# A change to a kernel

A Trainium2 kernel in raw Bass. Each change is traced through the code before it is run; then its result is given, and at the end why.

## The inputs

From the reference program:

~~~python
kernel_name = 'mk_gnn_preln_d2_gnn_r8_59b4fa'
~~~

The reference program's inputs, by name, type and shape:

~~~text
x: float32 [6250, 128]
src: int32 [106250]
dst: int32 [106250]
edge_type_16: int32 [106250]
L0_gnn_W1: float32 [128, 128]
L0_gnn_b1: float32 [128]
L0_gnn_W2: float32 [128, 128]
L0_gnn_b2: float32 [128]
L1_gnn_edge_emb_W: float32 [16, 32]
L1_gnn_msg_W: float32 [128, 160]
L1_gnn_msg_b: float32 [128]
L1_gnn_upd_W: float32 [128, 128]
L1_gnn_upd_b: float32 [128]
L1_gnn_ln_g: float32 [128]
L1_gnn_ln_b: float32 [128]
~~~

## The kernel

This version passes the check below. Parts that the changes do not touch are left out, as marked.

~~~python
import concourse.bass as bass
from concourse import mybir
from contextlib import ExitStack
P = 128
C = 8
GE = C * P
GROUPS_STEP = 4
STEPS_MAIN = 13
BLOCK_C = GROUPS_STEP * C
GROUPS = 2 * STEPS_MAIN * GROUPS_STEP
def gnn_program(nc, N, x, src, dst, first_dst, etype_cols, etype, W1T, b1, W2T, b2, embT, msgWT, msg_b,
                updWT, upd_b, ln_g, ln_b, out):
    fp32 = mybir.dt.float32
    fp16 = mybir.dt.float16
# ... lines 15 to 19 left out
    F = x.shape[1]
    TILES = x.shape[0] // P
    SPILL = 3
    BUCKETS = TILES + SPILL
    ETD, TYPES = embT.shape
    LAYERS = 3
    B = STEPS_MAIN
    FIRST_GROUP = B * GROUPS_STEP
    BLOCK_COLS = (B + 1) * BLOCK_C
    WIN_G, WIN_B = P, 2 * P
    WINDOWS = TILES + 1
    COLS = WINDOWS * P + P
    UNITS = []
    while sum(map(len, UNITS)) < BUCKETS:
        at = sum(map(len, UNITS))
        UNITS.append(range(at, at + (7 if len(UNITS) < 4 else 6)))
    U, J = len(UNITS), 7
    R = 13
    assert sum(map(len, UNITS)) == BUCKETS == 4 * R and U % 2 == 0
    assert N + WIN_G <= COLS and N - 1 + WIN_B <= COLS
    HALVES = ((0, 4), (4, 3))
    STEP = 7
    STEPS = TILES // STEP
    EPS = 1e-5
    K3 = 3
    ctx = ExitStack()
    with ctx:
        def sb(name, shape, dt=fp32):
            return ctx.enter_context(nc.sbuf_tensor(name, shape, dt))
        def sem(name):
            return ctx.enter_context(nc.semaphore(name))
        def sems(name, n):
            return [sem(f"{name}{k}") for k in range(n)]
        tab = [nc.dram_tensor(f"table{k}", (TILES * P, F if k == 2 else K3 * F), fp32 if k == 2 else bf16,
                              kind="Internal").ap() for k in range(LAYERS)]
        tab_v = [t.rearrange("(t p) f -> p t f", p=P) for t in tab]
        src_tab = nc.dram_tensor("src_tab", (B + 1, BUCKETS, P), bf16, kind="Internal").ap()
        type_tab = nc.dram_tensor("type_tab", (B + 1, BUCKETS, P), bf16, kind="Internal").ap()
# ... lines 58 to 62 left out
        src_all = sb("src_all", [P, (GROUPS + 2) * C], i32)
        dst_all = sb("dst_all", [P, GROUPS * C], i32)
        base_all = sb("base_all", [P, GROUPS], i32)
        rel = sb("rel", [P, GROUPS * C])
        far = sb("far", [P, GROUPS * C])
        tile_no = sb("tile_no", [P, BLOCK_COLS], fp16)
# ... lines 69 to 75 stand in the diff
        far_w = sb("far_w", [P, C])
        fb_idx_cols = sb("fb_idx_cols", [P, C], i32)
# ... lines 78 to 85 stand in the diff
        third = sb("third", [P, 1])
        masks = sb("masks", [P, K3])
        ones = sb("ones", [P, P])
        ones_b = sb("ones_b", [P, P], bf16)
        ident = sb("ident", [P, P])
        below = sb("below", [P, P], fp16)
# ... lines 92 to 98 left out
        bias_in = sb("bias_in", [K3, 4, F])
        bias_parts = sb("bias_parts", [K3, 4, F], bf16)
        bias_masks = sb("bias_masks", [K3, K3])
# ... lines 102 to 104 left out
        type_p = sb("type_p", [P, K3, F], bf16)
        type_rows = sb("type_rows", [P, F], bf16)
        idx = [sb(f"idx{s}", [P, C], i32) for s in range(2)]
        rows = [sb(f"rows{s}", [P, C, K3 * F], bf16) for s in range(2)]
# ... lines 109 to 111 left out
        hot_b = [h[:, :, :].rearrange("p c f -> p (c f)").bitcast(bf16)[:, 0:GE].rearrange("p (c f) -> p c f", f=P)
                 for h in hot]
        src_in = [sb(f"src_in{s}", [P, J * P], bf16) for s in range(2)]
        src_hot = [sb(f"src_hot{s}", [P, J * P], bf16) for s in range(2)]
# ... lines 116 to 119 left out
        htab = sb("htab", [P, TILES, K3 * F], bf16)
# ... lines 121 to 128 left out
        def carve(region, at, shape, dt, size):
# ... lines 130 to 132 left out
            a = region[0:shape[0], at // 4:(at + n * size + 3) // 4]
# ... lines 134 to 136 left out
            return a, at + (n * size + 3) // 4 * 4
        def carver(region):
            at = [0]
            def take(shape, dt=fp32, size=4):
                a, at[0] = carve(region, at[0], shape, dt, size)
                return a
            return take
        region_a = sb("region_a", [P, 6300])
        take = carver(region_a)
# ... lines 146 to 153 stand in the diff
        rslot = [take([P, n, F]) for _, n in HALVES]
        oslot = [take([P, n, F]) for _, n in HALVES]
        has_in = [take([K3, n * P], bf16, 2) for _, n in HALVES]
        rinv = [take([P, n * P]) for _, n in HALVES]
        region_b = sb("region_b", [P, 7500])
        take = carver(region_b)
        BC, T = BLOCK_C, TILES
        in_tile = take([P, T, BC], fp16, 2)
        seen = take([P, T, BC], fp16, 2)
        prod = take([P, T, BC], fp16, 2)
        scan_mask = take([P, T, BC], fp16, 2)
        coded = take([P, 2 * BUCKETS, BC], fp16, 2)
        slot_hot = take([P, BC, P], fp16, 2)
# ... lines 167 to 173 stand in the diff
        bias_f = [take([K3, 4, F]) for _ in range(2)]
        bias_p = [take([K3, 4, F], bf16, 2) for _ in range(K3)]
        take = carver(region_b)
        types_in = [take([P, GE], i32) for _ in range(2)]
        types_hot = [take([P, GE], bf16, 2) for _ in range(2)]
        btypes_in = [take([P, J * P], bf16, 2) for _ in range(2)]
        btypes_hot = [take([P, J * P], bf16, 2) for _ in range(2)]
        tile_cols = sb("tile_cols", [P, T], fp16)
        banks = ctx.enter_context(nc.psum_tensor("banks", [P, 8, 512], fp32))
        sum_ps = [banks[:, 0, 2 * s * P:(2 * s + 1) * P] for s in range(2)]
        cnt_ps = [banks[:, 0, (2 * s + 1) * P:(2 * s + 2) * P] for s in range(2)]
        bsum_ps = banks[:, 1, 0:WIN_B]
        bcnt_ps = banks[:, 2, 0:WIN_B]
        before_ps = banks[:, 3, 0:T]
        table_ps = banks[:, 3, 64:64 + 2 * BUCKETS]
        code_T_ps = banks[0:BUCKETS, 3, 256:512]
        pick_ps = [banks[:, 4 + k, 0:K3 * F] for k in range(4)]
        type_ps = banks[:, 2:4, :].rearrange("p b (c f) -> p (b c) f", f=F)
        message_ps = [banks[:, 4 + 2 * s:6 + 2 * s, :].rearrange("p b (t f) -> p (b t) f", f=F) for s in range(2)]
# ... lines 193 to 207 left out
        hot_ready = sems("hot_ready", 4)
# ... lines 209 to 216 left out
        src_loaded = sems("src_loaded", U)
        src_hot_ready = sem("src_hot_ready")
        dst_hot_ready = sem("dst_hot_ready")
        unit_picked = sem("unit_picked")
# ... lines 221 to 226 stand in the diff
        coded_ready = sem("coded_ready")
        table_done = sem("table_done")
        code_f_ready = sem("code_f_ready")
        code_T_done = sem("code_T_done")
# ... lines 231 to 259 left out
        z_ready = sems("z_ready", 2)
        scaled = sems("scaled", 2)
        out_ready = sems("out_ready", 2)
        stored = sems("stored", 2)
# ... lines 264 to 270 stand in the diff
            if peel:
                step(0, True)
            with eng.Fori(1 if peel else 0, n) as i:
                step(i, False)
        class Steps:
            def __init__(self, eng):
                self.eng, self.base, self.n = eng, 0, 0
            def done(self, ins):
                ins.then_inc(dve_step, 1)
                self.n += 1
            def wait(self):
                self.eng.wait_ge(dve_step, self.base + self.n)
# ... lines 283 to 290 left out
        class Count:
            def __init__(self, eng, layer, b, first, own=()):
                self.eng, self.layer, self.b, self.first = eng, layer, b, first
                self.K = b + layer * B
# ... lines 295 to 305 left out
            def unit(self, u, last_step=False, since=0):
                return self(U, u + 1 - (U if last_step else 0) - since * B * U)
# ... lines 308 to 319 left out
        part = lambda k: slice(k * F, (k + 1) * F)
# ... lines 321 to 325 left out
        def _(sp):
            sp.dma_start(src_all[:, 0:GROUPS * C], src).then_inc(edges_in, 16)
            sp.dma_start(src_all[:, GROUPS * C:], src[:, FIRST_GROUP * C:(FIRST_GROUP + 2) * C]).then_inc(edges_in, 16)
# ... lines 329 to 332 left out
            for to, w in ((w1, W1T), (w2, W2T), (wm, msgWT[0:F, :]), (wt, msgWT[F:F + ETD, :]), (wu, updWT)):
                sp.dma_start(to[:, :], w).then_inc(weights_in, 16)
            for k in range(P // TYPES):
                sp.dma_start(emb[:, k, :], embT).then_inc(weights_in, 16)
            for k, b in enumerate((b1, b2, msg_b, upd_b)):
                sp.dma_start(bias_in[:, k, :], b.partition_broadcast(K3)).then_inc(weights_in, 16)
# ... lines 339 to 345 left out
            def load_types(to, g, done):
                sp.dma_start(to, etype[bass.ds(g, 1), 0:1, :].rearrange("a r e -> (a r) e").broadcast_to([P, GE]))\
                    .then_inc(done, 16)
            def store_table(i, layer):
                for h in range(2):
# ... lines 351 to 354 left out
                    sp.dma_start(tab_v[layer][:, tiles(i, h), :], oslot[h] if layer == 2 else htab[:, tiles(i, h), :])\
                        .then_inc(stored[h], 16)
            def load_rinv(i, layer, first=False):
                for h, (_, n) in enumerate(HALVES):
                    if not first:
                        sp.wait_ge(mean_ready[h], i * 2 + layer * 2 * STEPS if layer < 2 else i + 4 * STEPS)
                    sp.dma_start(rinv[h], one_row(rinv_tab)[:, nodes(i, h)].broadcast_to([P, n * P])).then_inc(rinv_loaded[h], 16)
            def load_all_rinv(layer):
                sp.wait_ge(added[4], (layer + 1) * B)
                loop(sp, STEPS, lambda i, first: load_rinv(i, layer, first), peel=True)
            def load_unit(layer, b, u):
                slots = len(UNITS[u]) * P
                for k, (tab_, to) in enumerate(((src_tab, src_in), (type_tab, btypes_in))):
                    if k == 0 or layer == 2:
                        sp.dma_start(to[u % 2][:, 0:slots],
                                     tab_[bass.ds(b, 1), UNITS[u][0]:UNITS[u][-1] + 1, :].rearrange("a t s -> a (t s)")
                                     .broadcast_to([P, slots])).then_inc(src_loaded[u], 16)
            store_codes(0, 1)
            loop(sp, STEPS, lambda i, first: store_table(i, 0))
            for layer in range(LAYERS):
                def step(b, first):
                    c = Count(sp, layer, b, first, [(32, 32)] if layer == 0 else [])
                    for u in range(U):
                        if layer == 0:
                            sp.wait_ge(code_T_stored, c(32, 32))
                        if u >= 2 or not first or layer == 0:
                            if not (c.none and u < 2):
                                sp.wait_ge(src_hot_ready, c.unit(u - 2))
# ... lines 383 to 393 left out
                if layer < 2:
                    for u in range(2):
                        sp.wait_ge(src_hot_ready, (layer + 1) * B * U + u - 1)
# ... lines 397 to 416 left out
            with sp.If(sp.value_load(flag[0:1, 0:1], min_val=0, max_val=P) > 0):
                sp.wait_ge(added[4], LAYERS * B)
# ... lines 419 to 422 left out
                loop(sp, GROUPS, fb_step, peel=True)
# ... lines 424 to 431 left out
            sp.wait_ge(code_T_stored, 32 * (B + 1))
        @block.gpsimd
        def _(pool):
            def iota(to, pattern, base, mult):
                nc.gpsimd.iota(to, pattern, base=base, channel_multiplier=mult,
                               allow_small_or_imprecise_dtypes=True).then_inc(consts, 1)
# ... lines 438 to 444 stand in the diff
            iota(part_i[:, 0:1], [[0, 1]], 0, 1)
            nc.gpsimd.memset(ones_b[:, :], 1.0).then_inc(consts, 1)
            nc.gpsimd.memset(eps[:, :], EPS).then_inc(consts, 1)
            nc.gpsimd.memset(ones[:, :], 1.0).then_inc(consts, 1)
# ... lines 449 to 455 left out
            def clear_sums(layer):
                for i in range(STEPS):
                    for h, (t0, n) in enumerate(HALVES):
# ... lines 459 to 462 left out
            def table_complete(layer):
                for h in range(2):
                    pool.wait_ge(stored[h], 16 * STEPS * (layer + 1))
            def gather(layer, to, cols, done):
                for c in range(C):
                    nc.gpsimd.indirect_dma_start(
                        out=to[:, c, :], out_offset=None, in_=tab[layer],
                        in_offset=bass.IndirectOffsetOnAxis(ap=cols[:, c:c + 1], axis=0)).then_inc(done, 16)
            nc.gpsimd.memset(agg[:, :], 0.0).then_inc(sums_cleared, 1)
            for layer in range(LAYERS):
                to = rows_f if layer == 2 else rows
                def step(b, first):
                    c = Count(pool, layer, b, first)
                    for gi in range(GROUPS_STEP):
# ... lines 477 to 505 left out
        def _(act):
            def normalise(i, h, to, func, inp, k):
                t0, n = HALVES[h]
                for j in range(n):
                    t = bass.ds(i * STEP + (t0 + j), 1)
                    last = nc.scalar.activation(to[h][:, j:j + 1, :], inp(j, t), func,
# ... lines 512 to 517 left out
            def first_parts(i, h, layer, what, value):
                what.then_inc(h_ready[h], 1)
                act.wait_ge(h_ready[h], i * 2 + (layer * 2 * STEPS + 1))
                nc.scalar.activation(htab[:, tiles(i, h), part(0)], value[h], ACT.Copy).then_inc(h_ready[h], 1)
            def second_parts(i, layer):
                for h in range(2):
                    act.wait_ge(rest_h[h], i + (layer * STEPS + 1))
                    nc.scalar.activation(htab[:, tiles(i, h), part(1)], rslot[h], ACT.Copy).then_inc(second_h[h], 1)
# ... lines 526 to 534 left out
            act.wait_ge(consts, CONSTS)
            make_std(1)
            def first_rows(i, first, last):
                for h in range(2):
                    first_parts(i, h, 0, normalise(i, h, hslot, ACT.Relu, x_tiles, 0), hslot)
            table_steps(0, first_rows)
            for layer in range(LAYERS):
                def step(b, first):
                    c = Count(act, layer, b, first, [(U, k - 2 * B * U) for k in range(-1, U + 1)] if layer == 2
                              else [(BUCKETS // R, k) for k in range(BUCKETS // R + 1)])
                    for u in range(U):
                        if layer < 2:
                            for j, t in enumerate(UNITS[u]):
                                act.wait_ge(pick_done[t % R], c.bucket(t))
                                nc.scalar.activation(picked[u % 2][:, j, :], pick_ps[t % 4], ACT.Copy)\
                                    .then_inc(pick_read[t % R], 1)
                            continue
                        act.wait_ge(unit_picked, c.unit(u, since=2))
# ... lines 553 to 560 stand in the diff
                            nc.scalar.activation(rows_f[gi % 2], rows_f[gi % 2], ACT.Relu).then_inc(msgs_ready[gi], 1)
                loop(act, B, step, peel=layer != 1)
                if layer == 2:
                    act.wait_ge(far_known, 1)
                    with act.If(act.value_load(flag[0:1, 0:1], min_val=0, max_val=P) > 0):
                        def fb_step(g, first):
                            act.wait_ge(fb_pre, g + 1)
                            nc.scalar.activation(rows_f[0], rows_f[0], ACT.Relu).then_inc(fb_msgs, 1)
                        loop(act, GROUPS, fb_step)
                def layer0_rows(i, first, last):
                    for h in range(2):
                        act.wait_ge(post_done[h], i + 1)
                        first_parts(i, h, 1, nc.scalar.activation(hslot[h], post_ps[h][:, 0:HALVES[h][1], :], ACT.Relu),
                                    hslot)
                def layer1_h(i, first):
                    for h in range(2):
                        if not first:
                            act.wait_ge(tr_done[h], i)
                        normalise(i, h, hslot, ACT.Relu, x_tiles, 1).then_inc(z_ready[h], 1)
                def layer1_rows(i, first, last):
                    if not last:
                        layer1_h(i + 1, False)
                    for h in range(2):
                        act.wait_ge(y_done[h], i + 1)
                        if not first:
                            act.wait_ge(stored[h], i * 16 + 16 * 2 * STEPS)
                        first_parts(i, h, 2, nc.scalar.activation(oslot[h], post_ps[h][:, 0:HALVES[h][1], :], ACT.Copy),
# ... lines 588 to 594 left out
            act.wait_ge(added[4], LAYERS * B)
            def input_again(i, first):
                for h in range(2):
                    if not first:
                        act.wait_ge(post_read[h], i + STEPS)
                    normalise(i, h, hslot, ACT.Relu, x_tiles, 1).then_inc(h_ready[h], 1)
# ... lines 601 to 609 left out
        def _(pe):
            def mm(to, left, right, start=True, stop=True):
                return nc.tensor.matmul(to, left, right, start=start, stop=stop)
            pe.wait_ge(weights_in, WEIGHT_LOADS)
            pe.wait_ge(consts, CONSTS)
            mm(setup_ps[:, 0:F], emb[:, :, :].rearrange("e k t -> e (k t)"), wt[:, :]).then_inc(setup_done, 1)
            def window_sum(layer, s):
                for c in range(C):
                    if layer == 2:
                        last = mm(sum_ps[s], rows_f[s][:, c, :], hot[s][:, c, :], c == 0, c == C - 1)
                        continue
                    for k in range(K3):
                        last = mm(sum_ps[s], rows[s][:, c, part(k)], hot_b[s][:, c, :],
                                  (c, k) == (0, 0), (c, k) == (C - 1, K3 - 1))
                return last
            def window_count(s):
                for c in range(C):
                    mm(cnt_ps[s], ones_b[:, :], hot_b[s][:, c, :], c == 0, c == C - 1)
            def type_rows_of_group(s):
                for c in range(C):
                    last = mm(type_ps[:, c, :], types_hot[s][:, c * P:(c + 1) * P], type_rows[:, :])
                return last
            def sort_before(n, before):
# ... lines 633 to 635 left out
                for c in range(BLOCK_C):
                    last = mm(before_ps, below[:, :], in_tile[:, :, c], c == 0, c == BLOCK_C - 1)
                last.then_inc(before_done, 1)
            def sort_table(n):
                pe.wait_ge(coded_ready, n)
                for c in range(BLOCK_C):
                    last = mm(table_ps, slot_hot[:, c, :], coded[:, :, c], c == 0, c == BLOCK_C - 1)
                last.then_inc(table_done, 1)
            def sort_turn(n):
                pe.wait_ge(consts, CONSTS)
                pe.wait_ge(code_f_ready, n)
                for k in range(2):
                    last = nc.tensor.transpose(code_T_ps[:, k * P:(k + 1) * P], code_f[:, k, :], ident[:, :])
                last.then_inc(code_T_done, 1)
            def pick(layer, c, u, j):
                t, slots = UNITS[u][j], slice(j * P, (j + 1) * P)
                left = src_hot[u % 2][:, slots]
                tile = t if t < TILES else bass.ds(c.first_tile + (t - TILES), 1)
                if layer < 2:
                    return mm(pick_ps[t % 4], left, htab[:, tile, :])
                to = message_ps[u % 2][:, j, :]
                for k in range(K3):
                    mm(to, left, htab[:, tile, part(k)], k == 0, False)
                return mm(to, btypes_hot[u % 2][:, slots], type_rows[:, :], False, True)
            def slot_sum(layer, u, j):
# ... lines 661 to 672 stand in the diff
            sort_turn(1)
            far_n = None
            for layer in range(LAYERS):
                def unit(c, u):
                    if u < U:
                        pe.wait_ge(src_hot_ready, c.unit(u))
                    if u > 0:
                        pe.wait_ge(dst_hot_ready, c.unit(u - 1))
                    if u == 1 and not c.none:
                        pe.wait_ge(added[4], c.before())
                        if layer == 0:
                            pe.wait_ge(counted[4], c.before())
# ... lines 685 to 691 stand in the diff
                        if u > 0:
                            pe.wait_ge(messages_ready, c.unit(u - 1, since=2))
                            for j in range(len(UNITS[u - 1])):
                                last = slot_sum(layer, u - 1, j)
                            last.then_inc(unit_summed, 1)
                        return
                    for j in range(J):
                        if u < U and j < len(UNITS[u]):
                            t = UNITS[u][j]
                            if t >= 4 or not c.none:
                                pe.wait_ge(pick_read[(t - 4) % R], c.bucket(t - 4))
                            pick(layer, c, u, j).then_inc(pick_done[t % R], 1)
                        if u > 0 and j < len(UNITS[u - 1]):
                            t = UNITS[u - 1][j]
                            pe.wait_ge(pick_read[t % R], c.bucket(t))
                            last = slot_sum(layer, u - 1, j)
                    if u > 0:
                        last.then_inc(unit_summed, 1)
                def step(b, first):
                    c = Count(pe, layer, b, first, [
                        [(1, 2), (16 * C, 16 * C)] + [(BUCKETS // R, k) for k in range(BUCKETS // R + 1)],
                        [(16 * C, 16 * C)] + [(BUCKETS // R, k) for k in range(BUCKETS // R + 1)],
                        [(U, k - 2 * B * U) for k in range(-1, U + 1)]][layer])
                    c.first_tile = pe.value_load(first_tile[0:1, bass.ds(b * GROUPS_STEP, 1)], min_val=0,
                                                 max_val=TILES - SPILL)
                    for u in range(U):
                        gi = GROUP_AFTER.index(u) if u in GROUP_AFTER else None
                        unit(c, u)
# ... lines 720 to 733 left out
                        pe.wait_ge(hot_ready[gi], c.here())
# ... lines 735 to 752 left out
                if layer == 0:
                    pe.wait_ge(far_ready, 1)
                    mm(setup_ps[0:1, F:F + 1], far_one[:, 0:1], ones[:, 0:1]).then_inc(setup_done, 1)
                    pe.wait_ge(far_known, 1)
                    far_n = pe.value_load(flag[0:1, 0:1], min_val=0, max_val=P)
                with pe.If(far_n > 0):
                    def fb_group(g, first):
# ... lines 760 to 762 left out
                        def fb_window(w, first):
                            if layer == 2:
                                pe.wait_ge(fb_msgs, g + 1)
                            else:
                                pe.wait_ge(fb_gathered, g * (16 * C) + 16 * C * (layer * GROUPS + 1))
# ... lines 768 to 773 left out
                def node_products(h, left, weight, bias, bias_left):
                    for j in range(HALVES[h][1]):
                        at = slice(j * P, (j + 1) * P)
                        mm(post_ps[h][:, j, :], left[h][:, at], weight[:, :], True, False)
                        last = mm(post_ps[h][:, j, :], bias_left(h, at), bias_parts[:, bias, :], False, True)
# ... lines 779 to 792 left out
                if layer == 1:
                    def source_part(i, first):
                        for h, (_, n) in enumerate(HALVES):
# ... lines 796 to 798 left out
                            for j in range(n):
                                last = nc.tensor.transpose(tr_ps[h][:, j * P:(j + 1) * P], hslot[h][:, j, :], ident[:, :])
                            last.then_inc(tr_done[h], 1)
                        for h in range(2):
# ... lines 803 to 805 left out
                            node_products(h, mean_T, wm, 2, lambda h, at: ones_b[0:K3, :]).then_inc(y_done[h], 1)
                    loop(pe, STEPS, source_part, peel=True)
        @block.vector
        def _(dve):
            steps = Steps(dve)
            V = nc.vector
            def chained(*instructions):
                for make in instructions:
                    steps.done(make())
                    steps.wait()
            def tile_stats(source, i, h):
                t0, n = HALVES[h]
                for j in range(n):
                    t = bass.ds(i * STEP + (t0 + j), 1)
                    last = V.bn_stats(stats[:, t, :], source[:, t, :])
                return last
            def mean_and_var():
                steps.wait()
# ... lines 824 to 826 left out
                steps.wait()
# ... lines 828 to 830 left out
                steps.wait()
# ... lines 832 to 838 left out
            def rests(i, layer, value, first=False):
                for h in range(2):
# ... lines 841 to 843 left out
                    V.tensor_tensor(rslot[h], value[h], htab[:, tiles(i, h), part(0)], ALU.subtract).then_inc(rest_h[h], 1)
# ... lines 845 to 860 left out
            def split_over_partitions(value, p0, p1, p2, f0, f1, mask, to):
                chained(lambda: V.tensor_copy(p0, value),
                        lambda: V.tensor_tensor(f0, value, p0, ALU.subtract),
                        lambda: V.tensor_copy(p1, f0),
                        lambda: V.tensor_tensor(p2, f0, p1, ALU.subtract),
# ... lines 866 to 868 left out
                return V.scalar_tensor_tensor(out=to, in0=p2, scalar=mask[:, 2:3], in1=f1, op0=ALU.mult, op1=ALU.add)
# ... lines 870 to 874 left out
            steps.done(V.tensor_tensor(per_group(rel), per_group(dst_all),
                                       base_all[:, :].unsqueeze(2).broadcast_to([P, GROUPS, C]), ALU.subtract))
# ... lines 877 to 879 left out
            block_src, block_rel = src_all[:, 0:BLOCK_COLS], rel[:, 0:BLOCK_COLS]
            chained(lambda: V.tensor_single_scalar(first_tile[:, :], base_all[:, :], 7, op=ALU.arith_shift_right),
# ... lines 882 to 889 left out
                    lambda: V.scalar_tensor_tensor(out=float_c, in0=block_rel, scalar=float(WIN_B - 1), in1=float_c,
                                                   op0=ALU.is_le, op1=ALU.mult),
                    lambda: V.scalar_tensor_tensor(out=codes[:, 1, :], in0=block_rel, scalar=1.0, in1=float_c,
                                                   op0=ALU.add, op1=ALU.mult),
# ... lines 894 to 899 stand in the diff
                    .then_inc(in_tile_ready, 1)
            def sort_scan(n):
                dve.wait_ge(in_tile_ready, n)
                steps.done(V.tensor_tensor_scan(flat(seen), flat(scan_mask), flat(in_tile), 0.0, ALU.mult, ALU.add))
            def sort_before_tiles(n):
                dve.wait_ge(before_done, n)
                steps.wait()
                chained(lambda: V.tensor_tensor(prod, seen, before_ps.unsqueeze(2).broadcast_to([P, T, BC]), ALU.add))
                steps.done(V.tensor_tensor(prod, prod, in_tile, ALU.mult))
            def sort_ranks(b):
                steps.wait()
                chained(lambda: V.tensor_reduce(out=rank1[:, bass.ds(b * BC, BC)], in_=prod.rearrange("p t c -> p c t"),
# ... lines 912 to 919 stand in the diff
                    steps.wait()
                    steps.done(V.scalar_tensor_tensor(out=spill, in0=rank, scalar=float(2 * P), in1=beyond,
                                                      op0=ALU.is_le, op1=ALU.mult))
# ... lines 923 to 929 stand in the diff
                for at, m, code, tiles_of in ((k * BUCKETS, T, split_codes[0], in_tile),
                                              (k * BUCKETS + T, SPILL, split_codes[1], in_tile[:, bass.ds(own, SPILL), :])):
# ... lines 932 to 944 stand in the diff
                V.tensor_copy(code_f, code_i[:, M:3 * M].rearrange("p (k t) -> p k t", k=2)).then_inc(code_f_ready, 1)
            def sort_turned(b, n, stored_before):
                dve.wait_ge(code_T_done, n)
                if stored_before is not None:
# ... lines 949 to 954 stand in the diff
            for i in range(STEPS):
                for h in range(2):
                    steps.done(tile_stats(xres, i, h))
            mean_and_var()
# ... lines 959 to 981 left out
            for k in range(K3):
                steps.done(V.tensor_single_scalar(masks[:, k:k + 1], third[:, :], float(k), op=ALU.is_equal))
# ... lines 984 to 987 left out
            def make_hot(layer, s, cols):
                to = hot[s][:, :, :] if layer == 2 else hot_b[s]
                return V.tensor_tensor(to, (columns if layer == 2 else columns_b)[:, :].unsqueeze(1).broadcast_to([P, C, P]),
                                       cols.unsqueeze(2).broadcast_to([P, C, P]), ALU.is_equal)
# ... lines 992 to 994 left out
            for layer in range(LAYERS):
# ... lines 996 to 1005 left out
                def group_add(gi, b, count, before):
                    dve.wait_ge(summed[gi], count)
                    window_add(gi, b * GROUPS_STEP + (FIRST_GROUP + gi), WIN_G, sum_ps[gi % 2], cnt_ps[gi % 2], before)
                def last_adds(b, count, unit):
                    group_add(3, b, count, count)
                    dve.wait_ge(unit_summed, unit)
                    window_add(4, b * GROUPS_STEP, WIN_B, bsum_ps, bcnt_ps, count)
                cleared_at = 2 if layer == 0 else 2 + layer * (2 * STEPS + 1)
                def main(b, first):
                    c = Count(dve, layer, b, first, [(16, 16), (16 * C, 16 * C)] + [
                        [(1, 2), (32, 32)] + [(BUCKETS // R, k) for k in range(BUCKETS // R + 1)],
                        [(BUCKETS // R, k) for k in range(BUCKETS // R + 1)],
                        [(32, 32 - 2 * B * 16)] + [(U, k - 2 * B * U) for k in range(-1, U + 1)]][layer])
                    def source_hot(u):
                        dve.wait_ge(src_loaded[u], c.here(16) if layer < 2 else c(32, 32 - 2 * B * 16))
                        s, m = u % 2, len(UNITS[u])
                        if layer == 2 and not (first and u < 2):
                            dve.wait_ge(unit_picked, c.unit(u - 2, since=2))
                        elif layer < 2 and not (c.none and u < 2):
                            t = UNITS[u - 2][-1] - (0 if u >= 2 else BUCKETS)
                            dve.wait_ge(pick_done[t % R], c.bucket(t))
                        if layer == 2:
                            V.tensor_scalar(btypes_hot[s][:, 0:m * P], btypes_in[s][:, 0:m * P], type_no[:, 0:1], None,
                                            ALU.is_equal)
                        V.tensor_scalar(src_hot[s][:, 0:m * P], src_in[s][:, 0:m * P], part_no[:, 0:1], None, ALU.is_equal)\
                            .then_inc(src_hot_ready, 1)
# ... lines 1032 to 1047 stand in the diff
                                dve.wait_ge(types_done[(gi + 2) % 4], b if gi < 2 else b + 1)
                            make_types_hot(gi % 2).then_inc(types_hot_ready[gi], 1)
                    def group_rows(gi):
                        g = b * GROUPS_STEP + (FIRST_GROUP + gi)
                        dve.wait_ge(gathered[gi], c.here(16 * C))
                        V.tensor_copy(idx[gi % 2][:, :], src_all[:, bass.ds((g + 2) * C, C)])\
                            .then_inc(idx_ready[(gi + 2) % 4], 1)
# ... lines 1055 to 1060 stand in the diff
                            source_hot(u + 1)
                        if u in GROUP_HOT and (layer == 2 or u > 0):
                            group_hot(GROUP_HOT.index(u))
                        destination_hot(u)
                        if u == 0 and not first:
                            last_adds(b - 1, c.before(), c.unit(U - 1, last_step=True))
                        if u == 0 and layer < 2:
                            group_hot(0)
                        if layer == 0:
# ... lines 1070 to 1077 left out
                                sort_ranks(b + 1)
                                own = sort_codes(b + 1, 0)
                            elif u == 4:
                                sort_codes(b + 1, 1, own)
                            elif u == 6:
# ... lines 1083 to 1090 stand in the diff
                                dve.wait_ge(sums_cleared, cleared_at)
                            group_add(gi, b, c.here(), None if c.none and gi == 0 else c.before() if gi == 0 else c.here())
                rows_at = GROUP_HOT if layer == 2 else GROUP_AFTER
                if layer == 0:
                    steps.loop(B, SORT_STEPS, main, peel=True)
                else:
                    loop(dve, B, main, peel=True)
                if layer == 0:
                    mask = region_b[:, 0:GROUPS * C]
                    spare = region_b[:, GROUPS * C:GROUPS * C + B * BC]
                    halves = ((slice(0, B * BC), WIN_B), (slice(B * BC, GROUPS * C), WIN_G))
                    steps.wait()
                    chained(lambda: V.tensor_single_scalar(mask, rel[:, :], 0.0, op=ALU.is_lt))
                    for at, size in halves:
                        steps.done(V.scalar_tensor_tensor(out=far[:, at], in0=rel[:, at], scalar=float(size - 1),
                                                          in1=mask[:, at], op0=ALU.is_gt, op1=ALU.max))
                    steps.wait()
# ... lines 1108 to 1110 left out
                    chained(lambda: V.scalar_tensor_tensor(out=far[:, at], in0=rank1[:, at], scalar=float(2 * P),
                                                           in1=far[:, at], op0=ALU.is_gt, op1=ALU.max),
                            lambda: V.tensor_tensor(own, in_block(tile_no).rearrange("p (g c) -> p g c", c=C),
                                                    first_tile[:, 0:B * GROUPS_STEP].unsqueeze(2)
                                                    .broadcast_to([P, B * GROUPS_STEP, C]), ALU.subtract),
                            lambda: V.tensor_single_scalar(spare, mask[:, at], 0.0, op=ALU.is_lt),
                            lambda: V.scalar_tensor_tensor(out=spare, in0=mask[:, at], scalar=float(SPILL - 1), in1=spare,
                                                           op0=ALU.is_gt, op1=ALU.max),
                            lambda: V.scalar_tensor_tensor(out=spare, in0=rank1[:, at], scalar=float(P), in1=spare,
# ... lines 1120 to 1127 left out
                dve.wait_ge(added[4], (layer + 1) * B)
                dve.wait_ge(counted[4], B)
# ... lines 1130 to 1134 left out
                with dve.If(far_n > 0):
                    ADDS = 3 * WINDOWS + 1
                    def fb_group(g, first):
                        V.tensor_copy(fb_idx_cols[:, :], src_all[:, bass.ds(g * C, C)]).then_inc(fb_idx, 1)
# ... lines 1139 to 1141 left out
                        dve.wait_ge(fb_gathered, g * (16 * C) + 16 * C * (layer * GROUPS + 1))
# ... lines 1143 to 1145 left out
                        V.tensor_copy(far_w[:, :], far[:, bass.ds(g * C, C)]).then_inc(fb_added, 1)
                        def fb_window(w, first):
                            at = g * WINDOWS + w + (layer * FB_ALL + 1)
                            dve.wait_ge(fb_added, g * ADDS + w * 3 + (layer * ADDS * GROUPS + 1))
                            make_hot(layer, 0, far_w[:, :]).then_inc(fb_hot, 1)
                            dve.wait_ge(fb_hot, at)
                            V.tensor_single_scalar(far_w[:, :], far_w[:, :], float(-P), op=ALU.add).then_inc(fb_added, 1)
# ... lines 1153 to 1161 left out
                    dve.wait_ge(fb_added, (layer + 1) * ADDS * GROUPS)
                if layer == 0:
# ... lines 1164 to 1167 left out
                    steps.wait()
                    steps.done(split_over_partitions(bias_in[:, :, :], *bias_p, *bias_f, bias_masks,
                                                     bias_parts[:, :, :]))
                    steps.wait()
# ... lines 1172 to 1176 left out
                def means(i, first):
                    for h in range(2):
# ... lines 1179 to 1185 left out
                        if layer < 2:
                            V.tensor_single_scalar(has_in[h], rinv[h][0:K3, :], 0.0, op=ALU.is_gt).then_inc(mean_ready[h], 1)
                def residual(i):
                    to = xres if layer == 1 else hres
# ... lines 1190 to 1228 left out
def kernel(**inputs):
# ... lines 1230 to 1234 left out
    N, F = a["x"].shape
# ... lines 1236 to 1267 left out
~~~

## The check

Each version is built for the chip and then run in the instruction-level simulator with its race detector on. The run must end, and the outputs must be finite and agree with the reference within bounds. A version can fail by a data race, a semaphore race, a deadlock, NaN or inf, wrong values, a read of memory that it has not written, or a refusal by the build. The simulator fills memory that was never written with NaN and refuses most reads of bytes that still belong to an earlier tile.

## Change 1, to the kernel above

~~~diff
--- before.py
+++ after.py
@@ -69,7 +69,7 @@
         codes = sb("codes", [P, 2, BLOCK_COLS], fp16)
         first_tile = sb("first_tile", [P, GROUPS], i32)
         rank1 = sb("rank1", [P, BLOCK_COLS])
-        slot_dst = sb("slot_dst", [P, (B + 1) * BUCKETS])
+        slot_dst = sb("slot_dst", [P, (B + 1) * BUCKETS, 2], bf16)
         far_max = sb("far_max", [P, 1])
         far_one = sb("far_one", [P, 1])
         flag = sb("flag", [1, 1], i32)
@@ -78,8 +78,8 @@
         columns = sb("columns", [P, P])
         columns_b = sb("columns_b", [P, P], bf16)
         columns1_b = sb("columns1_b", [P, WIN_B], bf16)
-        columns1 = sb("columns1", [P, WIN_B])
         columns1_h = sb("columns1_h", [P, P], fp16)
+        rel_pairs = sb("rel_pairs", [P, (GROUPS - B * GROUPS_STEP) * C, 2], bf16)
         part_no = sb("part_no", [P, 1])
         part_i = sb("part_i", [P, 2], i32)
         type_no = sb("type_no", [P, 1])
@@ -146,8 +146,10 @@
         dst_hot = [take([P, J, WIN_B], bf16, 2) for _ in range(2)]
         picked = [take([P, J, K3 * F], bf16, 2) for _ in range(2)]
         take = carver(region_a)
-        dst_hot_f = [take([P, J, WIN_B]) for _ in range(2)]
-        messages = [take([P, J, F]) for _ in range(2)]
+        for _ in range(2):
+            take([P, J, WIN_B], bf16, 2)
+        message_parts = [take([P, J, K3 * F], bf16, 2) for _ in range(2)]
+        message_rest = [take([P, J, F]) for _ in range(2)]
         take = carver(region_a)
         mean_T = [take([P, n * P]) for _, n in HALVES]
         hslot = [take([P, n, F]) for _, n in HALVES]
@@ -167,7 +169,8 @@
         code_i = take([P, 3 * BUCKETS], i32)
         code_f = take([P, 2, BUCKETS])
         code_T = take([BUCKETS, 2 * P], bf16, 2)
-        sort_small = take([P, 4, BC])
+        sort_small = take([P, 3, BC])
+        slot_pairs = take([P, BC, 2], fp16, 2)
         split_codes = [take([P, 2, BC], fp16, 2) for _ in range(2)]
         take = carver(region_b)
         take([P, 4000])
@@ -221,6 +224,9 @@
         unit_summed = sem("unit_summed")
         pick_done = sems("pick_done", R)
         pick_read = sems("pick_read", R)
+        first_parts_ready = sem("first_parts_ready")
+        message_rests = sem("message_rests")
+        second_parts_ready = sem("second_parts_ready")
         messages_ready = sem("messages_ready")
         in_tile_ready = sem("in_tile_ready")
         before_done = sem("before_done")
@@ -264,7 +270,7 @@
         out_stored = sems("out_stored", 2)
         EDGE_LOADS = 5 * 16
         WEIGHT_LOADS = (11 + P // TYPES) * 16
-        CONSTS = 13
+        CONSTS = 12
         FB_ALL = GROUPS * WINDOWS
         block = ctx.enter_context(nc.Block())
         def loop(eng, n, step, peel=False):
@@ -438,7 +444,6 @@
             iota(columns[:, :], [[1, P]], 0, 0)
             iota(columns_b[:, :], [[1, P]], 0, 0)
             iota(columns1_b[:, :], [[1, WIN_B]], 1, 0)
-            iota(columns1[:, :], [[1, WIN_B]], 1, 0)
             iota(columns1_h[:, :], [[1, P]], 1, 0)
             iota(tile_cols[:, :], [[1, T]], 0, 0)
             iota(part_no[:, :], [[0, 1]], 0, 1)
@@ -553,8 +558,11 @@
                         if not (first and u < 2):
                             act.wait_ge(unit_summed, c.unit(u - 2))
                         m = len(UNITS[u])
-                        nc.scalar.activation(messages[u % 2][:, 0:m, :], message_ps[u % 2][:, 0:m, :], ACT.Relu)\
-                            .then_inc(messages_ready, 1)
+                        nc.scalar.activation(message_parts[u % 2][:, 0:m, part(0)], message_ps[u % 2][:, 0:m, :], ACT.Relu)\
+                            .then_inc(first_parts_ready, 1)
+                        act.wait_ge(message_rests, c.unit(u, since=2))
+                        nc.scalar.activation(message_parts[u % 2][:, 0:m, part(1)], message_rest[u % 2][:, 0:m, :], ACT.Copy)\
+                            .then_inc(second_parts_ready, 1)
                         if u in GROUP_HOT:
                             gi = GROUP_HOT.index(u)
                             act.wait_ge(pre_ready[gi], b + 1)
@@ -661,12 +669,14 @@
                 t = UNITS[u][j]
                 begin, end = t == 0, t == BUCKETS - 1
                 if layer == 2:
-                    return mm(bsum_ps, messages[u % 2][:, j, :], dst_hot_f[u % 2][:, j, :], begin, end)
+                    parts = message_parts[u % 2]
+                else:
+                    parts = picked[u % 2]
                 right = dst_hot[u % 2][:, j, :]
                 if layer == 0:
                     mm(bcnt_ps, ones_b[:, :], right, begin, end)
                 for k in range(K3):
-                    last = mm(bsum_ps, picked[u % 2][:, j, part(k)], right, begin and k == 0, end and k == K3 - 1)
+                    last = mm(bsum_ps, parts[:, j, part(k)], right, begin and k == 0, end and k == K3 - 1)
                 return last
             sort_before(1, None)
             sort_table(1)
@@ -685,7 +695,7 @@
                     if layer == 2:
                         if u < U:
                             if not (c.first and u < 2):
-                                pe.wait_ge(messages_ready, c.unit(u - 2, since=2))
+                                pe.wait_ge(message_rests, c.unit(u - 2, since=2))
                             for j in range(len(UNITS[u])):
                                 last = pick(layer, c, u, j)
                             last.then_inc(unit_picked, 1)
@@ -894,6 +904,10 @@
                     lambda: V.memset(scan_mask, 1.0),
                     lambda: V.memset(scan_mask[:, :, 0:1], 0.0))
             flat = lambda a: a.rearrange("p t c -> p (t c)")
+            def equal_pairs(to, numbers, pairs, n, size):
+                twos = lambda a: a.rearrange("p i (k two) -> p i k two", two=2)
+                return V.tensor_tensor(twos(to), twos(numbers.unsqueeze(1).broadcast_to([P, n, size])),
+                                       pairs.unsqueeze(2).broadcast_to([P, n, size // 2, 2]), ALU.is_equal)
             def sort_tiles(b):
                 V.tensor_tensor(in_tile, tile_cols[:, :].unsqueeze(2).broadcast_to([P, T, BC]),
                                 tile_no[:, bass.ds(b * BC, BC)].unsqueeze(1).broadcast_to([P, T, BC]), ALU.is_equal)\
@@ -912,8 +926,9 @@
                                                 axis=AX.X, op=ALU.add))
             def sort_codes(b, k, own=None):
                 rank = rank1[:, bass.ds(b * BC, BC)]
-                near, beyond, spill, slot = (sort_small[:, i, :] for i in range(4))
+                near, beyond, spill = (sort_small[:, i, :] for i in range(3))
                 two = lambda a: a.unsqueeze(1).broadcast_to([P, 2, BC])
+                pair = lambda a: a.unsqueeze(2).broadcast_to([P, BC, 2])
                 if k == 0:
                     steps.done(V.tensor_single_scalar(near, rank, float(P), op=ALU.is_le))
                     steps.done(V.tensor_single_scalar(beyond, rank, float(P), op=ALU.is_gt))
@@ -923,7 +938,7 @@
                     steps.done(V.tensor_tensor(split_codes[0], codes[:, :, bass.ds(b * BC, BC)], two(near), ALU.mult))
                     steps.wait()
                     steps.done(V.tensor_tensor(split_codes[1], codes[:, :, bass.ds(b * BC, BC)], two(spill), ALU.mult))
-                    steps.done(V.scalar_tensor_tensor(out=slot, in0=spill, scalar=float(-P), in1=rank,
+                    steps.done(V.scalar_tensor_tensor(out=slot_pairs, in0=pair(spill), scalar=float(-P), in1=pair(rank),
                                                       op0=ALU.mult, op1=ALU.add))
                     steps.wait()
                     own = dve.value_load(first_tile[0:1, bass.ds(b * GROUPS_STEP, 1)], min_val=0, max_val=TILES - SPILL)
@@ -932,13 +947,13 @@
                     V.tensor_tensor(coded[:, at:at + m, :], tiles_of,
                                     code[:, k, :].unsqueeze(1).broadcast_to([P, m, BC]), ALU.mult)
                 if k == 1:
-                    V.tensor_tensor(slot_hot, columns1_h[:, :].unsqueeze(1).broadcast_to([P, BC, P]),
-                                    slot.unsqueeze(2).broadcast_to([P, BC, P]), ALU.is_equal).then_inc(coded_ready, 1)
+                    equal_pairs(slot_hot, columns1_h[:, :], slot_pairs, BC, P).then_inc(coded_ready, 1)
                 return own
             def sort_slots(b, n):
                 dve.wait_ge(table_done, n)
                 M = BUCKETS
-                steps.done(V.tensor_copy(slot_dst[:, bass.ds(b * M, M)], table_ps[:, M:2 * M]))
+                steps.done(V.tensor_copy(slot_dst[:, bass.ds(b * M, M), :],
+                                         table_ps[:, M:2 * M].unsqueeze(2).broadcast_to([P, M, 2])))
                 chained(lambda: V.tensor_copy(code_i[:, 0:M], table_ps[:, 0:M]),
                         lambda: V.tensor_single_scalar(code_i[:, M:2 * M], code_i[:, 0:M], P - 1, op=ALU.bitwise_and),
                         lambda: V.tensor_single_scalar(code_i[:, 2 * M:3 * M], code_i[:, 0:M], 7, op=ALU.arith_shift_right))
@@ -949,6 +964,9 @@
                     dve.wait_ge(code_T_stored, stored_before)
                 V.tensor_copy(code_T, code_T_ps).then_inc(code_T_ready, 1)
             SORT_STEPS = 1 + 3 + 6 + 4
+            steps.wait()
+            V.tensor_copy(rel_pairs[:, :, :], rel[:, B * BLOCK_C:].unsqueeze(2).broadcast_to(
+                [P, (GROUPS - B * GROUPS_STEP) * C, 2]))
             dve.wait_ge(consts, CONSTS)
             sort_tiles(0)
             dve.wait_ge(x_in, 16)
@@ -1032,16 +1050,20 @@
                     def destination_hot(u):
                         if not (c.none and u < 2):
                             dve.wait_ge(unit_summed, c.unit(u - 2))
-                        to, numbers = (dst_hot_f, columns1) if layer == 2 else (dst_hot, columns1_b)
-                        for j, t in enumerate(UNITS[u]):
-                            last = V.tensor_scalar(to[u % 2][:, j, :], numbers[:, :],
-                                                   slot_dst[:, bass.ds(b * BUCKETS + t, 1)], None, ALU.is_equal)
-                        last.then_inc(dst_hot_ready, 1)
+                        m = len(UNITS[u])
+                        equal_pairs(dst_hot[u % 2][:, 0:m, :], columns1_b[:, :],
+                                    slot_dst[:, bass.ds(b * BUCKETS + UNITS[u][0], m), :], m, WIN_B)\
+                            .then_inc(dst_hot_ready, 1)
                     def group_hot(gi):
                         g = b * GROUPS_STEP + (FIRST_GROUP + gi)
                         if not (c.none and gi < 2):
                             dve.wait_ge(summed[(gi + 2) % 4], c.before() if gi < 2 else c.here())
-                        make_hot(layer, gi % 2, rel[:, bass.ds(g * C, C)]).then_inc(hot_ready[gi], 1)
+                        if layer == 2:
+                            make_hot(layer, gi % 2, rel[:, bass.ds(g * C, C)]).then_inc(hot_ready[gi], 1)
+                        else:
+                            equal_pairs(hot_b[gi % 2], columns_b[:, :],
+                                        rel_pairs[:, bass.ds((b * GROUPS_STEP + gi) * C, C), :], C, P)\
+                                .then_inc(hot_ready[gi], 1)
                         if layer == 2:
                             dve.wait_ge(types_loaded[gi], b * 16 + 16)
                             if gi > 1 or not first:
@@ -1055,6 +1077,17 @@
                         if layer == 2:
                             dve.wait_ge(types_done[gi], b + 1)
                             V.tensor_tensor(rows_f[gi % 2], type_ps, rows_f[gi % 2], ALU.add).then_inc(pre_ready[gi], 1)
+                    def message_rest_of(u):
+                        dve.wait_ge(first_parts_ready, c.unit(u, since=2))
+                        m = len(UNITS[u])
+                        V.scalar_tensor_tensor(out=message_rest[u % 2][:, 0:m, :], in0=message_ps[u % 2][:, 0:m, :], scalar=0.0,
+                                               in1=message_parts[u % 2][:, 0:m, part(0)], op0=ALU.max,
+                                               op1=ALU.subtract).then_inc(message_rests, 1)
+                    def third_message_part(u):
+                        dve.wait_ge(second_parts_ready, c.unit(u, since=2))
+                        m = len(UNITS[u])
+                        V.tensor_tensor(message_parts[u % 2][:, 0:m, part(2)], message_rest[u % 2][:, 0:m, :],
+                                        message_parts[u % 2][:, 0:m, part(1)], ALU.subtract).then_inc(messages_ready, 1)
                     source_hot(0)
                     for u in range(U):
                         if u + 1 < U:
@@ -1083,8 +1116,12 @@
                                 sort_slots(b + 1, n)
                             elif u == 7:
                                 sort_turned(b + 1, n, c(32, 32))
+                        if layer == 2:
+                            message_rest_of(u)
                         if u in rows_at:
                             group_rows(rows_at.index(u))
+                        if layer == 2:
+                            third_message_part(u)
                         if u - 1 in GROUP_AFTER[:3]:
                             gi = GROUP_AFTER.index(u - 1)
                             if first and gi == 0:
~~~

### Trace

1. Hunks in order.
 - `slot_dst` becomes bf16 pairs. `columns1` goes, `rel_pairs` comes, and CONSTS falls from 13 to 12 with one iota removed.
 - region_a, layer 2: `dst_hot_f` and `messages` become a skip over `dst_hot`, then `message_parts` and `message_rest`.
 - `sort_small` shrinks to 3 rows and `slot_pairs` (fp16) is added.
 - Three semaphores are new: `first_parts_ready`, `message_rests`, `second_parts_ready`. `messages_ready` moves from ACT to DVE.
 - ACT writes parts 0 and 1. PE sums three bf16 parts and waits on `message_rests` before reusing `message_ps`.
 - `equal_pairs` replaces the compares for `slot_hot`, `dst_hot` and `hot_b` (layers 0 and 1).
 - DVE gains `message_rest_of(u)` and `third_message_part(u)` around `group_rows`.

2. Shapes. `type_ps` puts 8 columns of F into two banks, so F=128. BUCKETS is 52, TILES 49, U 8 (four units of 7, four of 6). `numbers` reads as [0,n],[2,size/2],[1,2] and `pairs` as [2,n],[0,size/2],[1,2]. That is three free dims, and the Trainium skill gives tensor_tensor three 3-D patterns, with partitions taken from dim 0. The operands fit.

3. Are the narrow numbers exact? `slot_dst` holds 0 to 256, exact in bf16. Slots 1 to 128 are exact in fp16, and larger ranks (a block has 4096 edges) cannot round down to 128. Rel values outside 0..127 cannot round onto a valid column: 128 and above stay at least 128 in bf16, and negatives stay negative.

4. `rel_pairs`: B*BLOCK_C = 416 = FIRST_GROUP*C. The index `(b*4+gi)*C` ends at (48+3)*8+8 = 416, its exact length. `rel` is complete through `steps.wait()`. The copy has no increment of its own, but the next DVE instruction, in `sort_tiles(0)`, increments `in_tile_ready`. `dve.wait_ge(in_tile_ready, n)` stands before any use, and the Trainium skill calls this queue strict FIFO.

5. Sort steps: one `steps.done` for `slot` becomes one for `slot_pairs`, so SORT_STEPS still matches. `slot_pairs` takes 32*2*2 = 128 bytes, what the dropped row took. CONSTS loses one iota and one count.

6. region_a in bytes: dst_hot 2*3584 covers 0..7168. message_parts slots are 5376 each: 7168..12544 and 12544..17920. message_rest slots are 3584 each, ending at 25088. The region has 25200, so the layout fits.

7. Semaphore values in layer 2. `c.unit(u, since=2)` is U*b+u+1. At b=0, u=0 ACT brings `first_parts_ready` to 1; DVE waits 1, then raises `message_rests` to 1; ACT waits 1, writes part 1 and raises `second_parts_ready` to 1; DVE writes part 2 and raises `messages_ready` to 1. At b=5, u=3 each stands at 44, and at b=12, u=7 at 104. Each has one incrementing engine.

8. PSUM: DVE reads `message_ps` only after ACT's Relu is done, and PE refills that half after `message_rests` of u-2. The STT has one PSUM tensor input. It forms max(x,0) minus part 0, so the parts sum to the Relu result closely.

9. WAR on `message_rest[u%2]`: one reader two units back is ACT's Copy, closed on DVE by its own wait on `second_parts_ready` in `third_message_part(u-2)`; the other is DVE's own subtract there, closed through `messages_ready`, PE's `unit_summed`, ACT's wait on it and `first_parts_ready`. `message_parts` reuse is closed by ACT's `unit_summed` wait.

10. Can PE and DVE block each other? DVE now raises `messages_ready` of u after `group_rows`, which waits `types_done[gi]`. PE needs `messages_ready` of u in `unit(u+1)`. If PE multiplies the types right after unit u, this proceeds. The lines between `unit(c, u)` and the `hot_ready` wait are left out, so this stays open. No printed cycle exists.

11. Who held message_parts' bytes before layer 2? The other carve is mean_T 0..3584, hslot ..7168, rslot ..10752, oslot 10752..14336 (halves 2048 and 1536), has_in ..16128, rinv ..19712. At the end of layer 1, `store_table` sends `oslot[h] if layer == 2` to `tab[2]` by DMA. `message_parts[0]` covers 7168..12544, which includes oslot half 0 from 10752.

12. Who waits for that last store before ACT's write at b=0, u=0? ACT's printed waits there are `unit_picked`, and `unit_summed` is skipped by `not (first and u < 2)`. `unit_picked` follows PE, which followed `src_hot_ready` from DVE, which followed `src_loaded`. None carries `stored`. The printed `act.wait_ge(stored[h], i * 16 + 16 * 2 * STEPS)` covers only earlier stores, being tied to the next trip's oslot write; nothing printed follows the last one.

13. What ordered the old layout? oslot's bytes lay under `dst_hot_f[1]` (7168..14336), first written by DVE at u=1. GROUP_HOT contains 0, since the u=0 case is singled out for `layer == 2`. So at u=0 DVE ran `group_rows(0)` with its wait on `gathered[0]`, and Pool's `table_complete` waits `stored[h]` in full before gathering. That closed the old write. ACT's old `messages` began at 14336, past oslot.

14. Now the bytes change engine and move one unit earlier. `message_rest_of(0)` stands before `group_rows(0)`, and ACT's Relu into part(0) runs before DVE reaches the gather wait. In part(0), rows j have stride 768 bytes from 7168; j=5 starts at 11008, inside oslot half 0. The overlap is real bytes. In layers 0 and 1 `picked` had the same place, but the stores before them read `htab`, not oslot.

15. Could a hidden line close it? The layer preamble of DVE and the ends of the ACT and DVE layer code are left out. A `stored` wait there would order it, but no printed line does.

16. Weighing: arithmetic, shapes, space and the new handshake close. The write of `message_parts[0]` at layer 2, b=0, u=0 against the last DMA read of `oslot` has no printed order, because the path through `gathered` comes later. The hidden PE order of step 10 is a lesser risk. The forecast is a data race in SBUF, with real doubt left by the omitted lines.

Verdict before the run: it fails with a data race (chance of passing: 42 in 100).

### Result

The version failed with a data race.

~~~text
RaceCondition: Single-core race (core 0)
WRITE(region_a) without proper synchronization with prior op READ(region_a) that updates stored0 to 336, but this WRITE only waited on stored0 >= 320. The prior op is SDMA packets on HWDGE queue of SP (qSPDynamicHW) engines 0,1,2,3,4,5,6,7,8,9,10,11,12,13,14,15 (#337 on engine 0).
Prior Instruction I-516 :  SP DMACopy out=[dt.float32@table2_set:R[SP_tmp_514][[128, 128], [16384, 4], [1, 128]], R64[SP_bcreg1_lo:SP_bcreg1_hi]] in=[dt.float32@region_a_set+2688:[[6300, 128], [128, 4], [1, 128]], R64[SP_bcreg1_lo:SP_bcreg1_hi]] queue=qSPDynamicHW mode=Copy oob_is_err=True cce_op=AluOpType.bypass single_packet=False ant_dge_precooked=True  update:S[stored0]+=16
Current Instruction I-2613 : ACT Activation wait:S[unit_picked]>=1 out=[dt.bfloat16@region_a_set+3584:[[12600, 128], [384, 7], [1, 128]]] in=[dt.float32@banks_set+2048:[[4096, 128], [1, 896]], 0, 1, 0] func=ActivationFunctionType.Relu  update:S[first_parts_ready]++1
~~~

## Trying a fix

Step 12 found it: I-516 is the last store from `oslot[0]`, and ACT's first Relu into `message_parts[0]`, I-2613, knows only 320 of `stored0`'s 336. `message_parts[1]` likewise meets `oslot[1]`, so ACT needs both full counts before unit 0.

~~~diff
--- before.py
+++ after.py
@@ -558,4 +558,7 @@
                         if not (first and u < 2):
                             act.wait_ge(unit_summed, c.unit(u - 2))
+                        if first and u == 0:
+                            for h in range(2):
+                                act.wait_ge(stored[h], 16 * STEPS * LAYERS)
                         m = len(UNITS[u])
                         nc.scalar.activation(message_parts[u % 2][:, 0:m, part(0)], message_ps[u % 2][:, 0:m, :], ACT.Relu)\
~~~

Both waits ask for 16 * 7 * 3 = 336, the full count of table stores, so every read of `oslot` by those stores precedes ACT's writes; DVE inherits that order through `first_parts_ready`. The stores rest on layer 1 work that ACT has already issued, so a new cycle is unlikely. No space or increment changes. The left-out PE order around `types_done` and the later handshakes, which the race may have hidden, remain the main risk. Chance of passing: 77 in 100.

The patched version passed the check.

The run confirms that the printed ACT waits close the race and that the handshakes finish; the patched version was not run on a chip. It cures the fault. "ACT needs both full counts before unit 0" is too strong: `message_parts[0]` ends at 12544, below `oslot[1]` at 12800, so `stored[1]` could wait until `u == 1`.

## Why change 1 failed

The deciding rule, from the Trainium skill's DMA page, is that a DMA's completion count shows that it has finished with its bytes only once the count is full. Before the change, DVE made the first write of layer 2 to these bytes at `u == 1`, likely behind `gathered[0]` and Pool's `stored` wait (that call site is not printed), while ACT's `messages` lay past `oslot`. A chip could store overwritten rows in `tab[2]` (not run).

The trace in hindsight. The forecast was right. Steps 11 to 14 decided it, and they hold: the shared bytes, ACT's unguarded first Relu, and the move ahead of the `gathered[0]` wait. Step 12 described without numbers the gap that the message then counted. Step 13 rested on `table_complete` being called before the gather, a left-out line. The doubt of step 15 is settled: no hidden line gave ACT the full count of the last store before its first Relu. The doubt of step 10 is settled for the simulator, since the patched version has the same handshake and passed.

To carry over. When a change re-carves a shared region, list for each new first write the last earlier uses of those bytes, by engines and by DMAs, and check that the writing engine inherits the completion of each, for a DMA its full count, especially where the bytes pass to another engine or to an earlier point in the loop.
